# A change to a kernel

A Trainium2 kernel in Tile for eight cores. Each change is traced through the code before it is run; then its result is given, and at the end why.

## The inputs

From the reference program:

~~~python
kernel_name = 'mk_sandwich_d1_jaxref_r4_15874d'
~~~

The reference program's inputs, by name, type and shape, before any split over the cores:

~~~text
L0_attn_x: bfloat16 [4, 512, 1024]
L0_attn_w_qkv: bfloat16 [1536, 1024]
L0_attn_b_qkv: bfloat16 [1536]
L0_attn_w_o: bfloat16 [1024, 1024]
L0_attn_b_o: bfloat16 [1024]
L0_ffn_gate_w: bfloat16 [8, 1024]
L0_ffn_base_w: bfloat16 [1024, 1024]
L0_ffn_base_b: bfloat16 [1024]
L0_ffn_lora_A: bfloat16 [8, 16, 1024]
L0_ffn_lora_B: bfloat16 [8, 1024, 16]
~~~

## The kernel

This version passes the check below. Parts that the changes do not touch are left out, as marked.

~~~python
import math
from contextlib import ExitStack
import ml_dtypes
import numpy as np
import concourse.bass as bass
import concourse.tile as tile
from concourse import mybir
from concourse.kernels.custom_comms.operand import DstId, remote_transfer
from concourse.libnrt import (
    PhysicalAddress,
    get_dma_mask_from_physical,
    logical_to_physical_core_id,
)
BF = mybir.dt.bfloat16
F32 = mybir.dt.float32
ACT = mybir.ActivationFunctionType
ALU = mybir.AluOpType
AX = mybir.AxisListType
GROUPS = [list(range(8))]
EPS = 1e-5
def input_shard_spec():
    return {
        "L0_attn_x": (("core_a", "core_b"), None, None),
        "L0_attn_w_o": (("core_a", "core_b", "hbm"), None),
        "L0_ffn_base_w": (("core_a", "core_b", "hbm"), None),
        "L0_ffn_lora_A": (("core_a", "core_b", "hbm"), None, None),
        "L0_ffn_lora_B": (None, ("core_a", "core_b", "hbm"), None),
    }
# ... lines 29 to 47 left out
C_ID, C_PERM, C_ONE, C_COS, C_SIN, C_BLK, C_END = np.cumsum(
    [0, 128, 128, 128, 512, 512, 4]
).tolist()
SAFE = 63.0
def kernel(tc, ins, outs):
# ... lines 53 to 60 left out
    scale = 1.0 / math.sqrt(32.0)
    of = out.rearrange("b s d -> (b s) d")
# ... lines 63 to 72 left out
    ):
        ea = early.enter_context(tc.sbuf_pool(name="ea", bufs=1))
        wk = early.enter_context(tc.sbuf_pool(name="wk", bufs=2))
        nc.scalar.preload_act_table_set("natural_log_exp_and_others")
        xs = ea.tile([128, 4, 1024], BF, name="xs")
        ct = sb.tile([128, C_END], BF, name="ct")
        wq = ea.tile([128, 6, 1024], BF, name="wq")
        wor = ea.tile([128, 1024], BF, name="wor")
        wbs = ea.tile([128, 1024], BF, name="wbs")
        las = ea.tile([16, 1024], BF, name="las")
        lbs = ea.tile([128, 8, 16], BF, name="lbs")
        gws = ea.tile([8, 1024], BF, name="gws")
        brq = ea.tile([1, 768], BF, name="brq")
        brow = ea.tile([1, 512], BF, name="brow")
        brows = sb.tile([128, 2, 1024], BF, name="brows")
        xo = sb.tile([128, 2, 1024], BF, name="xo")
        def load_x(t, eng):
            eng.dma_start(out=xs[:, t, :], in_=x[0, t * 128 : (t + 1) * 128, :])
        def load_q(g):
            rows = w_qkv[bass.ds(hs_sp * 512, 512), :]
            nc.sync.dma_start(
                out=wq[:, g, :],
                in_=rows.rearrange("(j g d) i -> g j d i", j=4, g=4)[g],
            )
        epst = sb.tile([128, 1], F32, name="epst")
        warm = ea.tile([128, 512], BF, name="warm")
        nc.gpsimd.memset(warm[:], 1.0)
        nc.gpsimd.memset(epst[:], EPS)
        minus = sb.tile([128, 128], BF, name="minus")
        nc.gpsimd.memset(minus[:], -1.0)
        load_x(0, nc.sync)
        load_x(1, nc.scalar)
        nc.scalar.dma_start(out=ct[:, 0:C_COS], in_=ctab[:, 0:C_COS])
        load_x(2, nc.sync)
        load_x(3, nc.scalar)
        for i in range(2):
            nc.sync.dma_start(
                out=wq[:, 4 + i, :],
                in_=w_qkv[bass.ds(hs_sp * 128 + 1024 + 256 * i, 128), :],
            )
        load_q(0)
        nc.sync.dma_start(out=ct[:, C_COS:], in_=ctab[:, C_COS:C_END])
        for g in range(1, 4):
            load_q(g)
        nc.sync.dma_start(out=wor[:], in_=w_o[:, :])
        nc.sync.dma_start(out=wbs[:], in_=base_w[:, :])
        nc.sync.dma_start(
            out=xo[:],
            in_=x[0, bass.ds(hs_sp * 256, 256), :].rearrange("(t p) d -> p t d", t=2),
        )
# ... lines 123 to 132 left out
        nc.gpsimd.dma_start(out=lbs[:], in_=lora_B[:, :, :].rearrange("e o r -> o e r"))
        for i, b in enumerate((b_o, base_b)):
            nc.gpsimd.dma_start(
                out=brows[:, i, :], in_=b[:].unsqueeze(0).to_broadcast([128, 1024])
            )
        ident = ct[:, C_ID : C_ID + 128]
        pack_o = ea.tile([128, 1024], BF, name="pack_o")
        pack_f = ea.tile([128, 1280], BF, name="pack_f")
        ag_o = sb.tile([128, 8, 1024], BF, name="ag_o")
        ag_f = sb.tile([128, 8, 1280], BF, name="ag_f")
        xa = sb.tile([128, 4, 256], BF, name="xa")
        gath = [sb.tile([128, 7, 512], BF, name=f"gath{t}") for t in range(4)]
        cc = es.enter_context(
            tc.collective(
                replica_groups=GROUPS,
                shared_outs=[ag_o[:], ag_f[:]]
                + [xa[:]]
                + [a[:] for a in gath],
                sems=7,
            )
        )
        s_ago, s_agf = cc.sems[0:2]
        s_xa, s_out = cc.sems[2], cc.sems[3:7]
        def mm(o, l, r, start=True, stop=True):
            nc.tensor.matmul(o, l, r, start=start, stop=stop, skip_group_check=True)
        def rsqrt(var, scl, name):
            rs = wk.tile([128, 2], F32, name="rs_" + name)
            nc.scalar.activation(
                out=rs[:, 0:1], in_=var, func=ACT.Ln, bias=epst[:], scale=scl
            )
            nc.scalar.activation(
                out=rs[:, 1:2], in_=rs[:, 0:1], func=ACT.Exp, scale=-0.5
            )
            return rs[:, 1:2]
        def ln_stats(halves, name):
            st = wk.tile([128, 2, 6], F32, name="st_" + name)
            for i, h in enumerate(halves):
                nc.vector.bn_stats(out=st[:, i, :], in_=h)
            mv = wk.tile([128, 2], F32, name="mv_" + name)
            nc.vector.bn_aggr(out=mv[:], in_=st[:].rearrange("p a b -> p (a b)"))
            return mv[:, 0:1], rsqrt(mv[:, 1:2], 1.0, name)
        kz = [ea.tile([128, 512], BF, name=f"kz{j}") for j in range(4)]
        wos = ea.tile([128, 2, 4, 128], BF, name="wos")
        iota = sb.tile([128, 8], F32, name="iota")
        xT = ea.tile([128, 8, 512], BF, name="xT")
        wqT = [ea.tile([128, 8, 128], BF, name=f"wqT{i}") for i in range(6)]
        vs = ea.tile([128, 4, 4, 33], BF, name="vs")
        bcol = sb.tile([128, 6], F32, name="bcol")
        qk = [ea.tile([128, 512], BF, name=f"qk{g}") for g in range(4)]
        sq = [ea.tile([128, 512], BF, name=f"sq{g}") for g in range(5)]
        cosT, sinT = ct[:, C_COS : C_COS + 512], ct[:, C_SIN : C_SIN + 512]
        def evac(eng, dst, src):
            if eng == "act":
                nc.scalar.copy(out=dst, in_=src)
            else:
                nc.vector.tensor_copy(out=dst, in_=src)
        def turn(src, dst, eng, tag="t"):
            pt = ps.tile(
                [128, 8, 128], BF, name="pt", tag=tag, bufs=2 if tag == "t" else 1
            )
            for kt in range(8):
                nc.tensor.transpose(pt[:, kt, :], src(kt), ident)
            evac(eng, dst, pt[:])
        def turn_q(i, eng, tag="t"):
            turn(lambda kt: wq[:, i, kt * 128 : (kt + 1) * 128], wqT[i][:], eng, tag)
        xl, mr = {}, {}
        def stats1(t):
            mr[t] = ln_stats([xs[:, t, 0:512], xs[:, t, 512:1024]], "ln1")
        def norm1(t):
            xl[t] = wk.tile([128, 1024], BF, name="xl")
            nc.vector.tensor_scalar(
                out=xl[t][:], in0=xs[:, t, :], scalar1=mr[t][0], scalar2=mr[t][1],
                op0=ALU.subtract, op1=ALU.mult,
            )
        def turn_x(t, eng):
            turn(
                lambda kt: xl[t][:, kt * 128 : (kt + 1) * 128],
                xT[:, :, t * 128 : (t + 1) * 128], eng,
            )
        def proj_mm(pq, g, h, first):
            hs = slice(h * 256, (h + 1) * 256)
            for kt in range(8):
                mm(pq[:, hs], wqT[g][:, kt, :], xT[:, kt, hs], first and kt == 0, kt == 7)
        def rope_in(pq, g, eng):
            qb = wk.tile([128, 512], BF, name="qb", bufs=3)
            if eng == "act":
                nc.scalar.activation(
                    out=qb[:], in_=pq, func=ACT.Identity, bias=bcol[:, g : g + 1]
                )
            else:
                nc.vector.tensor_scalar(
                    out=qb[:], in0=pq, scalar1=bcol[:, g : g + 1], scalar2=None,
                    op0=ALU.add,
                )
            return qb
        def rope_turn(qb):
            pr = ps.tile([128, 512], F32, name="pr", tag="t")
            mm(pr[:], ct[:, C_PERM : C_PERM + 128], qb[:])
            return pr
        def rope_cos(qb, eng):
            t1 = wk.tile([128, 512], BF, name="t1", bufs=3)
            eng.tensor_mul(out=t1[:], in0=qb[:], in1=cosT)
            return t1
        def rope_sin(pr):
            t2 = wk.tile([128, 512], BF, name="t2", bufs=3)
            nc.vector.tensor_mul(out=t2[:], in0=pr[:], in1=sinT)
            return t2
        def rope_sum(g, t1, t2, js=None):
            if g < 4:
                nc.vector.tensor_add(out=qk[g][:], in0=t1[:], in1=t2[:])
                return
            for j in js:
                r = slice(32 * j, 32 * j + 32)
                nc.vector.tensor_add(out=kz[j][r, :], in0=t1[r, :], in1=t2[r, :])
        def square(g, qb):
            nc.gpsimd.tensor_mul(out=sq[g][:], in0=qb[:], in1=qb[:])
        def big():
            return ps.tile([128, 2, 512], F32, name="pqb", tag="big")[:, 0, :]
        with tc.manual_schedule(
            engines={
# ... lines 253 to 255 left out
        ):
            hs_pe = nc.tensor.partition_id() % 2
            wz = ps.tile([128, 512], F32, name="wz", tag="t")
            for i in range(9):
                mm(wz[:], warm[:, 0:128], warm[:])
            for j in range(4):
                nc.gpsimd.memset(kz[j][:], 0.0)
            nc.gpsimd.memset(vs[:, :, :, 32], 1.0)
            nc.gpsimd.iota(
                iota[:], pattern=[[1, 8]], base=0, channel_multiplier=0,
                allow_small_or_imprecise_dtypes=True,
            )
            nc.gpsimd.tensor_copy(
# ... lines 269 to 271 left out
            def idle(n):
                wz = ps.tile([128, 512], F32, name="wz", tag="t")
                for i in range(n):
                    mm(wz[:], warm[:, 0:128], warm[:])
            stats1(0)
            stats1(1)
# ... lines 278 to 289 left out
            pb = ps.tile([128, 6], F32, name="pb", tag="t")
            one1 = ct[0:1, C_ONE : C_ONE + 1]
            for g in range(4):
                mm(pb[:, g : g + 1], brow[:, g * 128 : (g + 1) * 128], one1)
            for i in range(2):
                mm(pb[:, 4 + i : 5 + i], brq[:, 512 + 128 * i : 640 + 128 * i], one1)
            pqk, pq0 = big(), big()
            nc.vector.tensor_copy(out=bcol[:], in_=pb[:])
            proj_mm(pqk, 4, 0, True)
            turn_q(0, "act", "o1")
            proj_mm(pqk, 4, 1, False)
            qbk = rope_in(pqk, 4, "act")
            t1k = rope_cos(qbk, nc.gpsimd)
            proj_mm(pq0, 0, 0, True)
            proj_mm(pq0, 0, 1, False)
            prk = rope_turn(qbk)
            qb0 = rope_in(pq0, 0, "act")
# ... lines 307 to 311 left out
            t2q = rope_sin(prq)
            rope_sum(0, t1q, t2q)
            rope_sum(4, t1k, t2k, (2, 3))
            square(4, qbk)
            square(0, qb0)
            turn_q(1, "act", "o1")
            turn_q(2, "act")
            turn_q(3, "act")
        def project(g, n):
            pq = ps.tile([128, 512], F32, name="pq", tag="t")
            for kt in range(8):
                mm(pq[:], wqT[g][:, kt, :], xT[:, kt, :], kt == 0, kt == 7)
                if kt % n == n - 1 and kt < 7:
                    yield
            qb = rope_in(pq[:], g, "dve")
            square(g, qb)
            t1 = rope_cos(qb, nc.vector)
            yield
            yield
            rope_sum(g, t1, rope_sin(rope_turn(qb)))
        wbc = ea.tile([128, 1024], BF, name="wbc")
        def centre():
            st = wk.tile([128, 2, 6], F32, name="st_b")
            for i in range(2):
                nc.vector.bn_stats(out=st[:, i, :], in_=wbs[:, i * 512 : (i + 1) * 512])
            mv = wk.tile([128, 2], F32, name="mv_b")
            nc.vector.bn_aggr(out=mv[:], in_=st[:].rearrange("p a b -> p (a b)"))
            nc.vector.tensor_scalar(
                out=wbc[:], in0=wbs[:], scalar1=mv[:, 0:1], scalar2=None,
                op0=ALU.subtract,
            )
        def packs():
            for a in range(2):
                nc.gpsimd.tensor_copy(
                    out=wos[:, a, :, :].rearrange("p g (j d) -> p g j d", j=4),
                    in_=wor[:, a * 512 : (a + 1) * 512].rearrange(
                        "p (j g d) -> p g j d", j=4, g=4
                    ),
                )
            turn(
                lambda i: wos[:, i // 4, i % 4, :],
                pack_o[:].rearrange("p (a b) -> p a b", a=8), "dve",
            )
            cc.remote_dma_broadcast_einops(
                ag_o[:], pack_o[:], remote_sem=s_ago, repeat="R p f -> S p R f"
            )
            yield
            turn(
                lambda kt: wbc[:, kt * 128 : (kt + 1) * 128],
                pack_f[:, 0:1024].rearrange("p (a b) -> p a b", a=8), "dve",
            )
            yield
            pt = ps.tile([128, 8, 128], BF, name="pt", tag="t")
            for kt in range(8):
                nc.tensor.transpose(
                    pt[:, 0, kt * 16 : (kt + 1) * 16],
                    las[:, kt * 128 : (kt + 1) * 128], ident[0:16, 0:16],
                )
                nc.tensor.transpose(
                    pt[:, 2, kt * 8 : (kt + 1) * 8],
                    gws[:, kt * 128 : (kt + 1) * 128], ident[0:8, 0:8],
                )
            nc.tensor.transpose(pt[:, 1, :], lbs[:].rearrange("p e r -> p (e r)"), ident)
            nc.vector.tensor_copy(
                out=pack_f[:, 1024:1280], in_=pt[:, 0:2, :].rearrange("p a b -> p (a b)")
            )
            nc.vector.tensor_copy(
                out=gT[:].rearrange("p a b -> p (a b)"), in_=pt[:, 2, 0:64]
            )
            cc.remote_dma_broadcast_einops(
                ag_f[:], pack_f[:], remote_sem=s_agf, repeat="R p f -> S p R f"
            )
            cc.wait_inc(s_ago, 16, acquire=[ag_o[:]])
            cc.wait_inc(s_agf, 16, acquire=[ag_f[:]])
        gT = sb.tile([128, 8, 8], BF, name="gT")
        aT = ea.tile([128, 2, 4, 256], BF, name="aT")
        def row_max(q, mT, mpad, cs):
            m32 = wk.tile([128, 4, 4], F32, name="m32", bufs=1)
            for qt in range(4):
                w = (qt + 1) * 128
                for j in range(4):
                    s = ps.tile([128, 512], F32, name="s", tag="t")
                    mm(s[:, 0:w], q[:, qt * 128 : w], kz[j][:, 0:w])
                    junk = wk.tile([128, 512], BF, name="junk", bufs=1)
# ... lines 396 to 404 left out
            pm = ps.tile([128, 512], BF, name="pm", tag="t")
# ... lines 406 to 410 left out
        def scores(q, kt, jp, mT=None, cs=None):
            q0 = kt * 128
            w = 512 - q0
            pT = wk.tile([128, 2, 512], BF, name="pT", bufs=6)
            if mT is None:
                st = ps.tile([128, 2, 512], F32, name="st", tag="big")
            for jj in range(2):
                j = jp * 2 + jj
                if mT is not None:
                    s1 = ps.tile([128, 512], F32, name="s1", tag="t")
                    mm(s1[:, 0:w], kz[j][:, q0 : q0 + 128], q[:, q0:512], True, False)
                    mm(
                        s1[:, 0:w], cs[:, 512 + 128 * j : 640 + 128 * j],
                        mT[:, q0:512], False, True,
                    )
                    nc.scalar.activation(
                        out=pT[:, jj, 0:w], in_=s1[:, 0:w], func=ACT.Exp, scale=scale
                    )
                else:
                    mm(st[:, jj, 0:w], kz[j][:, q0 : q0 + 128], q[:, q0:512])
            if mT is None:
                nc.scalar.activation(
                    out=pT[:, :, 0:w], in_=st[:, :, 0:w], func=ACT.Exp, scale=scale
                )
            nc.gpsimd.affine_select(
                out=pT[:, :, 0:128], in_=pT[:, :, 0:128], pattern=[[0, 2], [1, 128]],
                compare_op=ALU.is_ge, fill=0.0, base=0, channel_multiplier=-1,
            )
            return pT
        def new_po():
            po = [ps.tile([128, 512], F32, name="po", tag=f"o{h}", bufs=1) for h in range(2)]
            return [t[:, 0:264].rearrange("p (t j e) -> p t j e", t=2, j=4) for t in po]
        def weigh(po, kt, jp, pT):
            for jj in range(2):
                j = jp * 2 + jj
                for qt in range(kt, 4):
                    mm(
                        po[qt // 2][:, qt % 2, j, 0:33],
                        pT[:, jj, (qt - kt) * 128 : (qt - kt + 1) * 128],
                        vs[:, kt, j, :],
                        kt == 0 and j == 0 and qt % 2 == 0, kt == qt,
                    )
        def normalise(po, h):
            rz = wk.tile([128, 2, 4], F32, name="rz")
            am = wk.tile([128, 2, 4, 32], BF, name="am")
            nc.vector.reciprocal(out=rz[:], in_=po[h][:, :, :, 32])
            nc.vector.tensor_mul(
                out=am[:], in0=po[h][:, :, :, 0:32],
                in1=rz[:].unsqueeze(3).to_broadcast([128, 2, 4, 32]),
            )
            return am
        def flip(dst, am):
            pa = ps.tile([128, 2, 128], BF, name="pa", tag="t")
            for i in range(2):
                nc.tensor.transpose(
                    pa[:, i, :], am[:, i, :, :].rearrange("p j d -> p (j d)"), ident
                )
            nc.vector.tensor_scalar(
                out=dst, in0=pa[:].rearrange("p a b -> p (a b)"),
                scalar1=bcol[:, 5:6], scalar2=None, op0=ALU.add,
            )
        def check_norms():
            pn = ps.tile([128, 5, 4, 4], F32, name="pn", tag="t")
# ... lines 474 to 480 left out
            n2 = sb.tile([128, 2], BF, name="n2")
# ... lines 482 to 490 left out
            pn2 = ps.tile([1, 2, 128], BF, name="pn2", tag="t")
            for i in range(2):
                nc.tensor.transpose(pn2[:, i, :], n2[:, i : i + 1], ident)
            nm = sb.tile([1, 2], F32, name="nm")
            nc.vector.tensor_reduce(out=nm[:], in_=pn2[:], axis=AX.X, op=ALU.max)
            bound = sb.tile([1, 1], F32, name="bound")
# ... lines 497 to 501 left out
        flag = sb.tile([1, 1], mybir.dt.int32, name="flag")
        def halves(tag):
            if tag == "o":
                return [
                    ps.tile([128, 512], F32, name="pbo", tag=f"o{n}", bufs=1)[:]
                    for n in range(2)
                ]
            b = ps.tile([128, 2, 512], F32, name="pbig", tag=tag)
            return [b[:, n, :] for n in range(2)]
        def wo_bias(py):
            for n in range(2):
                mm(py[n], ident, brows[:, 0, n * 512 : (n + 1) * 512], True, False)
        def wo_part(py, lhs, half, g, last):
            for n in range(2):
                mm(
                    py[n].rearrange("p (r o) -> p r o", r=4), lhs,
                    ag_o[:, 4 * n : 4 * n + 4, bass.ds((half * 4 + g) * 128, 128)],
                    False, last,
                )
        def wo_own(py, t, g):
            wo_part(
                py,
                aT[:, bass.ds(hs_pe, 1), g, t * 128 : (t + 1) * 128].rearrange(
                    "p a b -> p (a b)"
                ),
                hs_pe, g, False,
            )
        def wo_other(py, t, g):
            wo_part(py, xa[:, g, t * 128 : (t + 1) * 128], 1 - hs_pe, g, g == 3)
        steps = [(g, kt, jp) for g in range(4) for kt in range(4) for jp in range(2)]
        def chain(*gens):
            for g in gens:
                yield from g
                yield
# ... lines 536 to 540 left out
        ):
            pTs, pos, flips = {}, {}, []
            def step_scores(i):
                g, kt, jp = steps[i]
                return scores(qk[g][:], kt, jp)
            centre()
            for i in (0, 1):
                pTs[i] = step_scores(i)
            pv = ps.tile([128, 4, 128], F32, name="pv", tag="o0", bufs=1)
            for t in range(4):
                for kt in range(8):
                    mm(
                        pv[:, t, :], xT[:, kt, t * 128 : (t + 1) * 128],
                        wqT[5][:, kt, :], t == 0 and kt == 0, kt == 7,
                    )
            nc.vector.tensor_copy(
                out=vs[:, :, :, 0:32], in_=pv[:].rearrange("p t (j d) -> p t j d", j=4)
            )
            def weigh_step(i):
                g, kt, jp = steps[i]
                if g not in pos:
                    pos[g] = new_po()
                weigh(pos[g], kt, jp, pTs.pop(i))
                if jp == 1 and kt % 2:
                    flips.append((i + 3, aT[:, kt // 2, g, :], normalise(pos[g], kt // 2)))
            for i in range(len(steps)):
                if i + 2 < len(steps):
                    pTs[i + 2] = step_scores(i + 2)
                if i:
                    weigh_step(i - 1)
                next(extra, None)
                while flips and flips[0][0] <= i:
                    flip(*flips.pop(0)[1:])
            for _ in extra:
                pass
            py0 = halves("big")
            wo_bias(py0)
            wo_own(py0, 0, 0)
            unsafe = nc.values_load(flag[:], min_val=0, max_val=1)
            weigh_step(len(steps) - 1)
            early_g = (0, 1)
            for g in early_g[1:]:
                wo_own(py0, 0, g)
            for f in flips:
                flip(*f[1:])
        with tc.If(unsafe > 0):
            cs = ea.tile([128, 1024], BF, name="cs")
            nc.sync.dma_start(out=cs[:], in_=ctab[:, C_END:])
            mT = ea.tile([128, 512], BF, name="mT")
            mpad = ea.tile([128, 4, 128], BF, name="mpad")
            nc.gpsimd.memset(mpad[:], 0.0)
            qg = ea.tile([128, 512], BF, name="qg")
            ag = ea.tile([128, 2, 256], BF, name="ag")
            qa = ea.tile([128, 4, 512], BF, name="qa")
            for g in range(4):
                nc.vector.tensor_copy(out=qa[:, g, :], in_=qk[g][:])
            with tc.For_i(0, 4, 1) as g:
# ... lines 598 to 610 left out
                )
            wo_bias(py0)
            for g in early_g:
                wo_own(py0, 0, g)
        for arm in tc.SwitchCoreId([mybir.EngineType.Pool], n=128):
            rank = arm.logical % 8
            base = arm.logical - rank
            dst = logical_to_physical_core_id(
                base + (rank ^ 1), arm.node_id_4, trn_type="TRN2"
            )
            pa = PhysicalAddress.from_phys(dst)
            free = get_dma_mask_from_physical(arm.pa.phys, dst)
            engines = [e for e in range(16) if free >> e & 1]
            cc.remote_dma_fused(
                [
                    remote_transfer(
                        dst_ids=[DstId(rid=pa.rid, pnc=pa.pnc)],
                        dma_engine_mask=sum(1 << e for e in engines[8 * i : 8 * i + 8]),
                        remote_sem=s_xa.sem,
                        src=aT[:, ~rank & 1, 2 * i : 2 * i + 2, :].rearrange(
                            "p a b -> p (a b)"
                        ),
                        dst=xa[:, 2 * i : 2 * i + 2, :].rearrange("p a b -> p (a b)"),
                    )
                    for i in range(2)
                ]
            )
        cc.wait_inc(s_xa, 16, acquire=[xa[:]])
        def store(ob, t, n):
            for arm in tc.SwitchCoreId(
                [mybir.EngineType.Pool, mybir.EngineType.SP], n=128
            ):
                rank = arm.logical % 8
                if rank:
                    dst = logical_to_physical_core_id(
                        arm.logical - rank, arm.node_id_4, trn_type="TRN2"
                    )
                    pa = PhysicalAddress.from_phys(dst)
                    cc.remote_dma_fused(
                        [
                            remote_transfer(
                                dst_ids=[DstId(rid=pa.rid, pnc=pa.pnc)],
                                dma_engine_mask=get_dma_mask_from_physical(
                                    arm.pa.phys, dst
                                ),
                                remote_sem=s_out[2 * t + n].sem,
                                src=ob,
                                dst=gath[2 * t + n][:, rank - 1, :],
                            )
                        ]
                    )
                else:
                    senders = (
                        logical_to_physical_core_id(
                            arm.logical + r, arm.node_id_4, trn_type="TRN2"
                        )
                        for r in range(1, 8)
                    )
                    cc.wait_inc(
                        s_out[2 * t + n],
                        sum(
                            bin(get_dma_mask_from_physical(p, arm.pa.phys)).count("1")
                            for p in senders
                        ),
                        acquire=[gath[2 * t + n][:]],
                    )
                    nc.sync.dma_start(out=of[t * 128 : (t + 1) * 128, n * 512 : (n + 1) * 512], in_=ob)
                    nc.sync.dma_start(
                        out=of[256:, n * 512 : (n + 1) * 512].rearrange("(r t p) d -> t p r d", r=7, t=2)[t],
                        in_=gath[2 * t + n][:],
                    )
        pys = [py0, None]
        c = [{}, {}]
        def rstd_of(var, bias, name):
            rs = wk.tile([128, 2], F32, name="rs_" + name)
            nc.scalar.activation(out=rs[:, 0:1], in_=var, func=ACT.Ln, bias=bias)
            nc.scalar.activation(
                out=rs[:, 1:2], in_=rs[:, 0:1], func=ACT.Exp, scale=-0.5
            )
            return rs
        def stats(parts, name):
            st = wk.tile([128, 2, 6], F32, name="st_" + name)
            for i, h in enumerate(parts):
                nc.vector.bn_stats(out=st[:, i, :], in_=h)
            mv = wk.tile([128, 2], F32, name="mv_" + name)
            nc.vector.bn_aggr(out=mv[:], in_=st[:].rearrange("p a b -> p (a b)"))
            return mv
        def stats_y(t):
            c[t]["mv1"] = stats(pys[t], "lny")
            c[t]["rs1"] = rstd_of(c[t]["mv1"][:, 1:2], epst[:], "lny")
        def residual(t):
            x1 = c[t]["x1"] = wk.tile([128, 1024], BF, name="x1")
            for n in range(2):
                ns = slice(n * 512, (n + 1) * 512)
                nc.vector.scalar_tensor_tensor(
                    out=x1[:, ns], in0=pys[t][n], scalar=c[t]["rs1"][:, 1:2],
                    in1=xo[:, t, ns], op0=ALU.mult, op1=ALU.add,
                )
        def turn_x1(t):
            x2T = c[t]["x2T"] = [
                wk.tile([128, 4, 128], BF, name=f"x2T{n}") for n in range(2)
            ]
            for n in range(2):
                pt = ps.tile([128, 4, 128], BF, name="pt", tag="t")
                for i in range(4):
                    kt = 4 * n + i
                    nc.tensor.transpose(
                        pt[:, i, :], c[t]["x1"][:, kt * 128 : (kt + 1) * 128], ident
                    )
                nc.scalar.copy(out=x2T[n][:], in_=pt[:])
        def x2(t, kt):
            return c[t]["x2T"][kt // 4][:, kt % 4, :]
        def small_mm(t):
            pl = c[t]["pl"] = ps.tile([128, 136], F32, name="pl", tag=f"o{t}", bufs=1)
            for kt in range(8):
                mm(pl[:, 128:136], x2(t, kt), gT[:, kt, :], kt == 0, kt == 7)
                mm(
                    pl[:, 0:128].rearrange("p (e r) -> p e r", e=8), x2(t, kt),
                    ag_f[:, :, 1024 + kt * 16 : 1024 + kt * 16 + 16], False, kt == 7,
                )
        def stats_x(t):
            x1 = c[t]["x1"]
            mv = c[t]["mv2"] = stats([x1[:, 0:512], x1[:, 512:1024]], "ln2")
            rs = c[t]["rs2"] = rstd_of(mv[:, 1:2], epst[:], "ln2")
            sd = wk.tile([128, 1], F32, name="sd")
            nc.scalar.activation(out=sd[:], in_=rs[:, 0:1], func=ACT.Exp, scale=0.5)
            dg = c[t]["dg"] = wk.tile([128, 128], BF, name="dg")
            nc.scalar.mul(out=dg[:], in_=ident, mul=sd[:])
            e2 = c[t]["e2"] = wk.tile([128, 1], F32, name="e2")
            nc.vector.tensor_scalar(
                out=e2[:], in0=mv[:, 1:2], scalar1=EPS, scalar2=EPS,
                op0=ALU.add, op1=ALU.mult,
            )
            ps1 = c[t]["ps1"] = wk.tile([128, 1], F32, name="ps1")
            nc.vector.tensor_scalar(
                out=ps1[:], in0=c[t]["mv1"][:, 0:1], scalar1=c[t]["rs1"][:, 1:2],
                scalar2=-1.0, op0=ALU.mult, op1=ALU.mult,
            )
        def route(t):
            pc = wk.tile([128, 136], F32, name="pc")
            nc.vector.scalar_tensor_tensor(
                out=pc[:], in0=nsum[:], scalar=c[t]["mv2"][:, 0:1], in1=c[t]["pl"][:],
                op0=ALU.mult, op1=ALU.add,
            )
            lg = pc[:, 128:136]
            mx = wk.tile([128, 8], F32, name="mx")
            nc.vector.max(out=mx[:], in_=lg)
            gsc = wk.tile([128, 4], F32, name="gsc")
            nc.vector.tensor_sub(out=gsc[:, 0:1], in0=mx[:, 1:2], in1=mx[:, 0:1])
            nc.scalar.activation(
                out=gsc[:, 1:2], in_=gsc[:, 0:1], func=ACT.Exp,
                scale=c[t]["rs2"][:, 1:2],
            )
            ix = wk.tile([128, 8], mybir.dt.uint32, name="ix")
            nc.vector.max_index(out=ix[:], in_max=mx[:], in_values=lg)
            ixf = wk.tile([128, 2], F32, name="ixf")
            nc.vector.tensor_copy(out=ixf[:], in_=ix[:, 0:2])
            nc.vector.tensor_scalar(
                out=gsc[:, 2:3], in0=gsc[:, 1:2], scalar1=0.5, scalar2=0.5,
                op0=ALU.mult, op1=ALU.add,
            )
            wf = wk.tile([128, 2, 8], F32, name="wf")
            nc.vector.tensor_scalar(
                out=wf[:, 1, :], in0=iota[:], scalar1=ixf[:, 1:2],
                scalar2=gsc[:, 1:2], op0=ALU.is_equal, op1=ALU.mult,
            )
            nc.vector.reciprocal(out=gsc[:, 3:4], in_=gsc[:, 2:3])
            nc.vector.scalar_tensor_tensor(
                out=wf[:, 0, :], in0=iota[:], scalar=ixf[:, 0:1], in1=wf[:, 1, :],
                op0=ALU.is_equal, op1=ALU.add,
            )
            hs = c[t]["hs"] = wk.tile([128, 8, 16], BF, name="hs")
            nc.vector.scalar_tensor_tensor(
                out=hs[:], in0=pc[:, 0:128].rearrange("p (e r) -> p e r", e=8),
                scalar=gsc[:, 3:4],
                in1=wf[:, 0, :].unsqueeze(2).to_broadcast([128, 8, 16]),
                op0=ALU.mult, op1=ALU.mult,
            )
        def base_mm(t, n):
            if n == 0:
                c[t]["pf"] = halves("big")
            pf = c[t]["pf"]
            o3 = pf[n].rearrange("p (r o) -> p r o", r=4)
            for kt in range(8):
                mm(
                    o3, x2(t, kt),
                    ag_f[:, 4 * n : 4 * n + 4, kt * 128 : (kt + 1) * 128], kt == 0, False,
                )
        def turn_h(t):
            ph = ps.tile([128, 128], BF, name="ph", tag=f"o{t}", bufs=1)
            nc.tensor.transpose(ph[:], c[t]["hs"][:].rearrange("p e r -> p (e r)"), ident)
            hT = c[t]["hT"] = wk.tile([128, 128], BF, name="hT")
            nc.scalar.copy(out=hT[:], in_=ph[:])
        def lora_mm(t, n):
            pf = c[t]["pf"]
            mm(pf[n], c[t]["dg"][:], brows[:, 1, n * 512 : (n + 1) * 512], False, False)
            mm(
                pf[n].rearrange("p (r o) -> p r o", r=4), c[t]["hT"][:],
                ag_f[:, 4 * n : 4 * n + 4, 1152:1280], False, True,
            )
        def finish_tile(t):
            pf, x1 = c[t]["pf"], c[t]["x1"]
            mv = stats(pf, "lnf")
            rs = rstd_of(mv[:, 1:2], c[t]["e2"][:], "lnf")
            k = wk.tile([128, 2], F32, name="k")
            nc.vector.tensor_scalar(
                out=k[:, 0:1], in0=mv[:, 0:1], scalar1=-1.0, scalar2=None, op0=ALU.mult
            )
            nc.vector.tensor_scalar(
                out=k[:, 1:2], in0=k[:, 0:1], scalar1=rs[:, 1:2],
                scalar2=c[t]["ps1"][:], op0=ALU.mult, op1=ALU.add,
            )
            on = wk.tile([128, 1024], BF, name="on")
            ob = wk.tile([128, 1024], BF, name="ob")
            for n in range(2):
                ns = slice(n * 512, (n + 1) * 512)
                nc.scalar.activation(
                    out=on[:, ns], in_=pf[n], func=ACT.Identity, bias=k[:, 1:2],
                    scale=rs[:, 1:2],
                )
                nc.vector.tensor_add(out=ob[:, ns], in0=on[:, ns], in1=x1[:, ns])
            return ob
        nsum = sb.tile([128, 136], F32, name="nsum")
        manual = {
            mybir.EngineType.PE, mybir.EngineType.Activation, mybir.EngineType.DVE,
        }
        with tc.manual_schedule(engines=manual):
            for g in (2, 3):
                wo_own(py0, 0, g)
            pn = ps.tile([128, 136], F32, name="pn", tag="t")
            for kt in range(8):
                mm(pn[:, 128:136], minus[:], gT[:, kt, :], kt == 0, kt == 7)
                mm(
                    pn[:, 0:128].rearrange("p (e r) -> p e r", e=8), minus[:],
                    ag_f[:, :, 1024 + kt * 16 : 1024 + kt * 16 + 16], False, kt == 7,
                )
            nc.vector.tensor_copy(out=nsum[:], in_=pn[:])
            py1 = pys[1] = halves("big")
            wo_bias(py1)
            for g in range(2):
                wo_own(py1, 1, g)
            for g in range(4):
                wo_other(py0, 0, g)
            for g in range(2, 4):
                wo_own(py1, 1, g)
            for g in range(4):
                wo_other(py1, 1, g)
        early.close()
        wk = late = es.enter_context(
            tc.sbuf_pool(name="late", bufs=2, reuse_waits="tile")
        )
        with tc.manual_schedule(engines=manual):
            stats_y(0)
            residual(0)
            turn_x1(0)
            small_mm(0)
            stats_y(1)
            stats_x(0)
            base_mm(0, 0)
            residual(1)
            turn_x1(1)
            base_mm(0, 1)
            route(0)
            turn_h(0)
            stats_x(1)
            for n in range(2):
                lora_mm(0, n)
            small_mm(1)
            ob = finish_tile(0)
            base_mm(1, 0)
            route(1)
            base_mm(1, 1)
            turn_h(1)
            for n in range(2):
                lora_mm(1, n)
        for n in range(2):
            store(ob[:, n * 512 : (n + 1) * 512], 0, n)
        with tc.manual_schedule(engines=manual):
            ob = finish_tile(1)
        for n in range(2):
            store(ob[:, n * 512 : (n + 1) * 512], 1, n)
~~~

## The check

Each version is built for the chip and then run in the instruction-level simulator with its race detector on. The run must end, and the outputs must be finite and agree with the reference within bounds. A version can fail by a data race, a semaphore race, a deadlock, NaN or inf, wrong values, a read of memory that it has not written, or a refusal by the build. The simulator fills memory that was never written with NaN and refuses most reads of bytes that still belong to an earlier tile. Tile gives a tile its slot at its first write; tiles of one tag take their slots in the order in which the code first writes them, while other ready work may be reordered; a deadlock over slots is found when the kernel is built. The race detector takes semaphore waits and drains, with what follows from them, as order. Queue order serves between TensorE's matmuls and transposes, except in the row-tile case below; on another engine it does not order a compute instruction's write after an earlier compute instruction's read, whatever the distance. It also counts as data races, when nothing orders them, two engines on one PSUM bank and 32-partition quadrant, reads included; two matmuls from different row tiles of one tiling mode into one bank and quadrant; and two Pool instructions in which different Q7 cores both read or both write the same 16 partitions, the cores being counted from each operand's start partition. A wait on an engine's compute instruction covers its earlier compute instructions. Most reads of SBUF or PSUM bytes last written under another tensor's name are refused, padding included.

## Change 1, to the kernel above

~~~diff
--- before.py
+++ after.py
@@ -141,18 +141,23 @@
         ag_o = sb.tile([128, 8, 1024], BF, name="ag_o")
         ag_f = sb.tile([128, 8, 1280], BF, name="ag_f")
         xa = sb.tile([128, 4, 256], BF, name="xa")
-        gath = [sb.tile([128, 7, 512], BF, name=f"gath{t}") for t in range(4)]
+        near, far = range(1, 4), range(4, 8)
+        gath = [
+            sb.tile([128, len(r), 512], BF, name=f"gath{t}")
+            for t in range(4)
+            for r in (near, far)
+        ]
         cc = es.enter_context(
             tc.collective(
                 replica_groups=GROUPS,
                 shared_outs=[ag_o[:], ag_f[:]]
                 + [xa[:]]
                 + [a[:] for a in gath],
-                sems=7,
+                sems=11,
             )
         )
         s_ago, s_agf = cc.sems[0:2]
-        s_xa, s_out = cc.sems[2], cc.sems[3:7]
+        s_xa, s_out = cc.sems[2], cc.sems[3:11]
         def mm(o, l, r, start=True, stop=True):
             nc.tensor.matmul(o, l, r, start=start, stop=stop, skip_group_check=True)
         def rsqrt(var, scl, name):
@@ -246,6 +251,17 @@
                 nc.vector.tensor_add(out=kz[j][r, :], in0=t1[r, :], in1=t2[r, :])
         def square(g, qb):
             nc.gpsimd.tensor_mul(out=sq[g][:], in0=qb[:], in1=qb[:])
+        wbc = ea.tile([128, 1024], BF, name="wbc")
+        def centre():
+            st = wk.tile([128, 2, 6], F32, name="st_b")
+            for i in range(2):
+                nc.vector.bn_stats(out=st[:, i, :], in_=wbs[:, i * 512 : (i + 1) * 512])
+            mv = wk.tile([128, 2], F32, name="mv_b")
+            nc.vector.bn_aggr(out=mv[:], in_=st[:].rearrange("p a b -> p (a b)"))
+            nc.vector.tensor_scalar(
+                out=wbc[:], in0=wbs[:], scalar1=mv[:, 0:1], scalar2=None,
+                op0=ALU.subtract,
+            )
         def big():
             return ps.tile([128, 2, 512], F32, name="pqb", tag="big")[:, 0, :]
         with tc.manual_schedule(
@@ -312,6 +328,7 @@
             t2q = rope_sin(prq)
             rope_sum(0, t1q, t2q)
             rope_sum(4, t1k, t2k, (2, 3))
+            centre()
             square(4, qbk)
             square(0, qb0)
             turn_q(1, "act", "o1")
@@ -329,17 +346,6 @@
             yield
             yield
             rope_sum(g, t1, rope_sin(rope_turn(qb)))
-        wbc = ea.tile([128, 1024], BF, name="wbc")
-        def centre():
-            st = wk.tile([128, 2, 6], F32, name="st_b")
-            for i in range(2):
-                nc.vector.bn_stats(out=st[:, i, :], in_=wbs[:, i * 512 : (i + 1) * 512])
-            mv = wk.tile([128, 2], F32, name="mv_b")
-            nc.vector.bn_aggr(out=mv[:], in_=st[:].rearrange("p a b -> p (a b)"))
-            nc.vector.tensor_scalar(
-                out=wbc[:], in0=wbs[:], scalar1=mv[:, 0:1], scalar2=None,
-                op0=ALU.subtract,
-            )
         def packs():
             for a in range(2):
                 nc.gpsimd.tensor_copy(
@@ -543,7 +549,6 @@
             def step_scores(i):
                 g, kt, jp = steps[i]
                 return scores(qk[g][:], kt, jp)
-            centre()
             for i in (0, 1):
                 pTs[i] = step_scores(i)
             pv = ps.tile([128, 4, 128], F32, name="pv", tag="o0", bufs=1)
@@ -575,14 +580,13 @@
                 pass
             py0 = halves("big")
             wo_bias(py0)
+            weigh_step(len(steps) - 1)
+            early_g = (0, 1)
             wo_own(py0, 0, 0)
             unsafe = nc.values_load(flag[:], min_val=0, max_val=1)
-            weigh_step(len(steps) - 1)
-            early_g = (0, 1)
-            for g in early_g[1:]:
-                wo_own(py0, 0, g)
             for f in flips:
                 flip(*f[1:])
+            wo_own(py0, 0, 1)
         with tc.If(unsafe > 0):
             cs = ea.tile([128, 1024], BF, name="cs")
             nc.sync.dma_start(out=cs[:], in_=ctab[:, C_END:])
@@ -636,49 +640,55 @@
                 ]
             )
         cc.wait_inc(s_xa, 16, acquire=[xa[:]])
+        def lanes(phys):
+            ms = [get_dma_mask_from_physical(p, phys[0]) for p in phys]
+            tight = 0
+            for m in ms[1:]:
+                if m != 0xFFFF:
+                    tight |= m
+            return [m & ~tight if m == 0xFFFF and m & ~tight else m for m in ms]
         def store(ob, t, n):
             for arm in tc.SwitchCoreId(
                 [mybir.EngineType.Pool, mybir.EngineType.SP], n=128
             ):
                 rank = arm.logical % 8
+                phys = [
+                    logical_to_physical_core_id(
+                        arm.logical - rank + r, arm.node_id_4, trn_type="TRN2"
+                    )
+                    for r in range(8)
+                ]
+                masks = lanes(phys)
                 if rank:
-                    dst = logical_to_physical_core_id(
-                        arm.logical - rank, arm.node_id_4, trn_type="TRN2"
-                    )
-                    pa = PhysicalAddress.from_phys(dst)
+                    pa = PhysicalAddress.from_phys(phys[0])
+                    k = 4 * t + 2 * n + (rank in far)
                     cc.remote_dma_fused(
                         [
                             remote_transfer(
                                 dst_ids=[DstId(rid=pa.rid, pnc=pa.pnc)],
-                                dma_engine_mask=get_dma_mask_from_physical(
-                                    arm.pa.phys, dst
-                                ),
-                                remote_sem=s_out[2 * t + n].sem,
+                                dma_engine_mask=masks[rank],
+                                remote_sem=s_out[k].sem,
                                 src=ob,
-                                dst=gath[2 * t + n][:, rank - 1, :],
+                                dst=gath[k][:, rank - (4 if rank in far else 1), :],
                             )
                         ]
                     )
                 else:
-                    senders = (
-                        logical_to_physical_core_id(
-                            arm.logical + r, arm.node_id_4, trn_type="TRN2"
+                    ns = slice(n * 512, (n + 1) * 512)
+                    nc.sync.dma_start(out=of[t * 128 : (t + 1) * 128, ns], in_=ob)
+                    for i, rs in enumerate((near, far)):
+                        k = 4 * t + 2 * n + i
+                        cc.wait_inc(
+                            s_out[k],
+                            sum(bin(masks[r]).count("1") for r in rs),
+                            acquire=[gath[k][:]],
                         )
-                        for r in range(1, 8)
-                    )
-                    cc.wait_inc(
-                        s_out[2 * t + n],
-                        sum(
-                            bin(get_dma_mask_from_physical(p, arm.pa.phys)).count("1")
-                            for p in senders
-                        ),
-                        acquire=[gath[2 * t + n][:]],
-                    )
-                    nc.sync.dma_start(out=of[t * 128 : (t + 1) * 128, n * 512 : (n + 1) * 512], in_=ob)
-                    nc.sync.dma_start(
-                        out=of[256:, n * 512 : (n + 1) * 512].rearrange("(r t p) d -> t p r d", r=7, t=2)[t],
-                        in_=gath[2 * t + n][:],
-                    )
+                        nc.sync.dma_start(
+                            out=of[rs[0] * 256 : (rs[-1] + 1) * 256, ns].rearrange(
+                                "(r t p) d -> t p r d", t=2, p=128
+                            )[t],
+                            in_=gath[k][:],
+                        )
         pys = [py0, None]
         c = [{}, {}]
         def rstd_of(var, bias, name):
@@ -702,6 +712,11 @@
             x1 = c[t]["x1"] = wk.tile([128, 1024], BF, name="x1")
             for n in range(2):
                 ns = slice(n * 512, (n + 1) * 512)
+                if t:
+                    yb = wk.tile([128, 512], BF, name="yb")
+                    nc.scalar.mul(out=yb[:], in_=pys[t][n], mul=c[t]["rs1"][:, 1:2])
+                    nc.vector.tensor_add(out=x1[:, ns], in0=yb[:], in1=xo[:, t, ns])
+                    continue
                 nc.vector.scalar_tensor_tensor(
                     out=x1[:, ns], in0=pys[t][n], scalar=c[t]["rs1"][:, 1:2],
                     in1=xo[:, t, ns], op0=ALU.mult, op1=ALU.add,
@@ -786,12 +801,12 @@
                 in1=wf[:, 0, :].unsqueeze(2).to_broadcast([128, 8, 16]),
                 op0=ALU.mult, op1=ALU.mult,
             )
-        def base_mm(t, n):
-            if n == 0:
+        def base_mm(t, n, kts=range(8)):
+            if "pf" not in c[t]:
                 c[t]["pf"] = halves("big")
             pf = c[t]["pf"]
             o3 = pf[n].rearrange("p (r o) -> p r o", r=4)
-            for kt in range(8):
+            for kt in kts:
                 mm(
                     o3, x2(t, kt),
                     ag_f[:, 4 * n : 4 * n + 4, kt * 128 : (kt + 1) * 128], kt == 0, False,
@@ -801,18 +816,22 @@
             nc.tensor.transpose(ph[:], c[t]["hs"][:].rearrange("p e r -> p (e r)"), ident)
             hT = c[t]["hT"] = wk.tile([128, 128], BF, name="hT")
             nc.scalar.copy(out=hT[:], in_=ph[:])
-        def lora_mm(t, n):
-            pf = c[t]["pf"]
-            mm(pf[n], c[t]["dg"][:], brows[:, 1, n * 512 : (n + 1) * 512], False, False)
-            mm(
-                pf[n].rearrange("p (r o) -> p r o", r=4), c[t]["hT"][:],
-                ag_f[:, 4 * n : 4 * n + 4, 1152:1280], False, True,
-            )
-        def finish_tile(t):
-            pf, x1 = c[t]["pf"], c[t]["x1"]
-            mv = stats(pf, "lnf")
-            rs = rstd_of(mv[:, 1:2], c[t]["e2"][:], "lnf")
-            k = wk.tile([128, 2], F32, name="k")
+        def bias_mm(t):
+            for n in range(2):
+                mm(
+                    c[t]["pf"][n], c[t]["dg"][:],
+                    brows[:, 1, n * 512 : (n + 1) * 512], False, False,
+                )
+        def lora_mm(t):
+            for n in range(2):
+                mm(
+                    c[t]["pf"][n].rearrange("p (r o) -> p r o", r=4), c[t]["hT"][:],
+                    ag_f[:, 4 * n : 4 * n + 4, 1152:1280], False, True,
+                )
+        def stats_f(t):
+            mv = stats(c[t]["pf"], "lnf")
+            rs = c[t]["rsf"] = rstd_of(mv[:, 1:2], c[t]["e2"][:], "lnf")
+            k = c[t]["k"] = wk.tile([128, 2], F32, name="k")
             nc.vector.tensor_scalar(
                 out=k[:, 0:1], in0=mv[:, 0:1], scalar1=-1.0, scalar2=None, op0=ALU.mult
             )
@@ -820,15 +839,22 @@
                 out=k[:, 1:2], in0=k[:, 0:1], scalar1=rs[:, 1:2],
                 scalar2=c[t]["ps1"][:], op0=ALU.mult, op1=ALU.add,
             )
-            on = wk.tile([128, 1024], BF, name="on")
-            ob = wk.tile([128, 1024], BF, name="ob")
+        def last(t):
+            pf, x1, k, rs = (c[t][i] for i in ("pf", "x1", "k", "rsf"))
+            on = [wk.tile([128, 512], BF, name=f"on{n}") for n in range(2)]
+            ob = [wk.tile([128, 512], BF, name=f"ob{n}") for n in range(2)]
+            nc.scalar.activation(
+                out=on[0][:], in_=pf[0], func=ACT.Identity, bias=k[:, 1:2],
+                scale=rs[:, 1:2],
+            )
+            nc.vector.tensor_scalar(
+                out=on[1][:], in0=pf[1], scalar1=rs[:, 1:2], scalar2=k[:, 1:2],
+                op0=ALU.mult, op1=ALU.add,
+            )
             for n in range(2):
-                ns = slice(n * 512, (n + 1) * 512)
-                nc.scalar.activation(
-                    out=on[:, ns], in_=pf[n], func=ACT.Identity, bias=k[:, 1:2],
-                    scale=rs[:, 1:2],
-                )
-                nc.vector.tensor_add(out=ob[:, ns], in0=on[:, ns], in1=x1[:, ns])
+                nc.vector.tensor_add(
+                    out=ob[n][:], in0=on[n][:], in1=x1[:, n * 512 : (n + 1) * 512]
+                )
             return ob
         nsum = sb.tile([128, 136], F32, name="nsum")
         manual = {
@@ -847,11 +873,9 @@
             nc.vector.tensor_copy(out=nsum[:], in_=pn[:])
             py1 = pys[1] = halves("big")
             wo_bias(py1)
-            for g in range(2):
-                wo_own(py1, 1, g)
             for g in range(4):
                 wo_other(py0, 0, g)
-            for g in range(2, 4):
+            for g in range(4):
                 wo_own(py1, 1, g)
             for g in range(4):
                 wo_other(py1, 1, g)
@@ -864,28 +888,31 @@
             residual(0)
             turn_x1(0)
             small_mm(0)
+            stats_x(0)
             stats_y(1)
-            stats_x(0)
             base_mm(0, 0)
+            route(0)
+            base_mm(0, 1, range(6))
+            turn_h(0)
             residual(1)
+            base_mm(0, 1, range(6, 8))
+            bias_mm(0)
+            lora_mm(0)
             turn_x1(1)
-            base_mm(0, 1)
-            route(0)
-            turn_h(0)
             stats_x(1)
-            for n in range(2):
-                lora_mm(0, n)
             small_mm(1)
-            ob = finish_tile(0)
+            stats_f(0)
             base_mm(1, 0)
             route(1)
+            ob = last(0)
             base_mm(1, 1)
             turn_h(1)
-            for n in range(2):
-                lora_mm(1, n)
+            bias_mm(1)
+            lora_mm(1)
         for n in range(2):
-            store(ob[:, n * 512 : (n + 1) * 512], 0, n)
+            store(ob[n][:], 0, n)
         with tc.manual_schedule(engines=manual):
-            ob = finish_tile(1)
+            stats_f(1)
+            ob = last(1)
         for n in range(2):
-            store(ob[:, n * 512 : (n + 1) * 512], 1, n)
+            store(ob[n][:], 1, n)
~~~

### Trace

1. Hunks in order.
 - `gath`: four tiles `[128,7,512]` become eight of `[128,3,512]` and `[128,4,512]` in pool `sb`, named `f"gath{t}"`. `sems` goes from 7 to 11 and `s_out` to `cc.sems[3:11]`.
 - `wbc` and `centre()` move earlier, so the DVE work runs in the first manual block after `rope_sum(4, ...)`.
 - The last `weigh_step` moves before `wo_own(py0, 0, 0)`. `wo_own(py0, 0, 1)` moves after the last flips.
 - `lanes` and `store`: new DMA masks, `k = 4*t + 2*n + (rank in far)`, two waits and two gathered stores per call.
 - `residual(1)`: a ScalarE scale into `yb`, then a DVE add.
 - `base_mm` takes `kts`. `lora_mm` is split into `bias_mm` and `lora_mm`. `finish_tile` is split into `stats_f` and `last`, with tiles `on0/on1` and `ob0/ob1`.
 - The `wo_own` and `wo_other` order and the tail order of both tiles change.

2. Indices of `gath` and `s_out`. The comprehension runs t' = 0..3 outside and (near, far) inside, so list index = 2t' + i. With t' = 2t+n that is 4t+2n+i, which equals `k`. First: t=0, n=0, near gives 0. Middle: t=1, n=0, far gives 5. Last: t=1, n=1, far gives 7. `cc.sems[3:11]` holds eight. Slot in tile: ranks 1..3 use `rank - 1` = 0..2, ranks 4..7 use `rank - 4` = 0..3. Both are inside the shapes.

3. Names of `gath`. The lines are
 `sb.tile([128, len(r), 512], BF, name=f"gath{t}") for t in range(4) for r in (near, far)`.
 The names by hand: gath0, gath0, gath1, gath1, gath2, gath2, gath3, gath3. `r` is not in the name and no `tag=` is given. Do the two share a slot? Tiles of one tag share `bufs` slots, sized to the largest. In this code a tile's name serves as its tag where none is passed: `wk.tile([128, 1024], BF, name="xl")` is called once per t to rotate over two buffers, while tiles that must live together have distinct names (`kz{j}`, `qk{g}`, `wqT{i}`, and the old `gath{t}`). If the assigned variable were the tag, the old four `gath` tiles would already share. So near and far of one t' share a tag.

4. How many slots has that tag? The opening of `sb` is in lines 63 to 72, left out. With two buffers everywhere that is near 154 KiB. Printed `ea` tiles add xs 8, wq 12, xT 8, wqT 12, wor, wbs, las, gws, warm, brq and brow about 11.5, pack_o and pack_f 4.5, kz 4, qk 4, sq 5, wos 2, wbc 2, aT 4, `cs`, `mT`, `mpad`, `qg`, `ag`, `qa` about 10 (KiB): about 87, before `wk`. 154 + 87 exceeds the about 208 KiB usable that the Trainium skill states for SBUF. Every other printed `sb` name is written once. So the sum leaves one buffer per tag as the consistent reading, though the line itself is unseen.

5. What follows with one slot? Both tiles are handed to the collective at once: `+ [a[:] for a in gath]`, entered on `es` and used until the end. Peers write into both: a rank 1 core sends to `gath[0][:, 0, :]` and a rank 4 core to `gath[1][:, 0, :]`, so both need a standing address from before the first send. The first `gath0` holds the only slot, and its last read is the store DMA `in_=gath[k][:]` in `store`. The second `gath0` needs the slot already as a shared output, ahead of that read. The first tile's release lies after the collective, and the collective waits for the second tile's slot: a cycle, which the build finds.

6. Masks. `lanes(phys)` depends only on the group's eight physical ids, and every arm of one group builds the same `phys`, so sender and receiver agree. The wait sums `bin(masks[r]).count("1")` over `near` or `far`, matching the senders to that semaphore. The guard `m & ~tight` prevents an empty mask. Each semaphore has a single wait per run, so the counting closes.

7. Output slices: near gives rows 256..1024, `(r t p)` with t=2, p=128, so r=3. Far gives 1024..2048, r=4. `[t]` leaves p r d, matching the tiles.

8. `centre()` moved. `wbs` is written by the sync DMA `out=wbs[:], in_=base_w[:, :]`, queued before this block, and `wbc` is an `ea` tile read later by `packs`. `st_b` and `mv_b` occur once each. DVE only waits for a load that waits for nothing in the block.

9. Moved `weigh_step`. It uses tags o0/o1, not py0's `big` banks. `early_g` is still set before the `If`. `wo_own(py0, 0, 1)` reads `aT[..., 1, 0:128]`, flipped many steps earlier. The bias matmuls with start came first in `wo_bias(py0)`, so the accumulation is unaffected.

10. `big` slots in the tail. py0 and py1 occupy two tiles. pf of tile 0 is first written at `base_mm(0, 0)`, after `stats_y(0)` and `residual(0)` read py0. pf of tile 1 at `base_mm(1, 0)` follows `residual(1)`, the last reader of py1. No cycle arises on PE, ACT and DVE in written order.

11. The split `base_mm(0, 1, range(6))`, then `turn_h(0)`, then `range(6, 8)`. Start is set only at kt=0. The transpose in between writes `ph` in tag o0, a different bank, so pf[1]'s bits stay. `pl` in o0 was read by `route(0)` earlier. `bias_mm(0)` reads `dg` from `stats_x(0)`, also earlier.

12. `yb`: ScalarE reads PSUM and writes SBUF, with a `[128,1]` multiplier as already used for `dg`; legal. In `last`, ACT reads pf[0] and DVE reads pf[1], separate banks. `on{n}` and `ob{n}` here do carry their index, two tiles per tag over two buffers.

13. Weighing. The arithmetic, PSUM order and semaphore counts hold. The duplicated `gath{t}` name is the one fault, and it stands before any schedule question: two simultaneously live shared tiles compete for one slot. The unseen `sb` opening is the remaining doubt. The forecast is a slot deadlock found at build.

Verdict before the run: it deadlocks (chance of passing: 14 in 100).

### Result

The version deadlocked.

~~~text
concourse.bass_interp.DeadlockException: Deadlock detected!
Tile gath0_158 (needed by I-166, InstRemoteDMABroadcastHostgenTriggerAnt from kernel.py::150) is waiting for a slot of tag 'gath0' (without tag= or offset=, a tile's tag is its name) of pool 'sb' (bufs=1); all of that tag's slots are held by gath0_157.
Tile gath1_160 (needed by I-166, InstRemoteDMABroadcastHostgenTriggerAnt from kernel.py::150) is waiting for a slot of tag 'gath1' (without tag= or offset=, a tile's tag is its name) of pool 'sb' (bufs=1); all of that tag's slots are held by gath1_159.
Tile gath2_162 (needed by I-166, InstRemoteDMABroadcastHostgenTriggerAnt from kernel.py::150) is waiting for a slot of tag 'gath2' (without tag= or offset=, a tile's tag is its name) of pool 'sb' (bufs=1); all of that tag's slots are held by gath2_161.
Tile gath3_164 (needed by I-166, InstRemoteDMABroadcastHostgenTriggerAnt from kernel.py::150) is waiting for a slot of tag 'gath3' (without tag= or offset=, a tile's tag is its name) of pool 'sb' (bufs=1); all of that tag's slots are held by gath3_163.
If the tiles on a line above must be live at the same time, raise bufs= for their tag or give some of them another tag.
Core 0, ins I-639, InstRemoteDMABroadcastHostgenTriggerAnt from kernel.py::361 deadlocked waiting for instruction I-166, InstRemoteDMABroadcastHostgenTriggerAnt from kernel.py::150 to complete in instruction I-639
Core 0, ins I-700, InstRemoteDMABroadcastHostgenTriggerAnt from kernel.py::387 deadlocked waiting for instruction I-166, InstRemoteDMABroadcastHostgenTriggerAnt from kernel.py::150 to complete in instruction I-700
Core 0, ins I-700, InstRemoteDMABroadcastHostgenTriggerAnt from kernel.py::387 deadlocked waiting for instruction I-639, InstRemoteDMABroadcastHostgenTriggerAnt from kernel.py::361 to start in instruction I-700
[cut]
~~~

## Trying a fix

Steps 3 to 5 of the trace found this fault: the message's tags 'gath0' to 'gath3' in pool 'sb' (bufs=1) are each held by the near tile (gath0_157) while I-166 at line 150, the collective's opening, also needs the far one (gath0_158). Each tile needs its own name.

~~~diff
--- before.py
+++ after.py
@@ -144,5 +144,5 @@
         near, far = range(1, 4), range(4, 8)
         gath = [
-            sb.tile([128, len(r), 512], BF, name=f"gath{t}")
+            sb.tile([128, len(r), 512], BF, name=f"gath{t}_{r[0]}")
             for t in range(4)
             for r in (near, far)
~~~

The names become gath0_1, gath0_4 and so on up to gath3_4, eight tags with one slot each, so I-166 waits for none. The eight tiles take 4 x 7 x 1024 = 28672 bytes per partition, the total of the old four, so space should hold. The remaining risk is a fault that the build stop hid: the masks and counts per semaphore, or the PSUM and slot order of the rewritten tail. The trace found none there. Chance of passing: 77 in 100.

The patched version passed the check.

The patched version passed, which confirms the cause and shows that the second fault feared in the forecast did not appear; it was not run on a chip. The patch cures the fault: eight tags give the eight live tiles their own bytes. It gives up nothing of the change and adds no order. The `gath` line is the only printed place that needed mending.

## Why change 1 failed

The rule that decides the case is printed in the message: without `tag=` or `offset=`, a tile's tag is its name. A tag in a pool with `bufs=1` has one slot where its tiles pass no `bufs=` of their own, and the collective's opening needs every buffer in `shared_outs` at once. Before the change the comprehension ran over `t` alone, so `name=f"gath{t}"` gave each of the four tiles a tag of its own.

On a chip. The build stops while the instructions are being ordered, so no program exists and nothing reaches a chip.

The trace in hindsight. Steps 3 to 5 decided it, and they hold. Step 4 inferred one buffer per tag from a size estimate because the pool's opening is left out; the message prints `bufs=1`, which settles it. Step 3's reading that the name serves as the tag is settled too. Step 6 says "Each semaphore has a single wait per run": the triples (t, n, i) give eight distinct `k`, so this holds. Step 9 says that `aT[..., 1, 0:128]` was "flipped many steps earlier": with `flips.append((i + 3, ...` at i = 11 for g = 1, kt = 1, the flip is at step 14 of 32. For the other half of `aT`, which `hs_pe` selects on odd cores, i = 15 with kt = 3 gives step 18, so it holds. The other parts of the change that the trace cleared stand unaltered in the patched version, which passed.

To carry over. When a list of long-lived tiles gains a second loop variable, check that the tiles that must be live together differ in name or tag, or that `bufs=` of their shared tag covers them all; in a pool with `bufs=1`, two such tiles of one tag that pass no `bufs=` of their own cannot both get a slot.
